# A change to a kernel

A Trainium2 kernel in Tile for eight cores. Each change is traced through the code before it is run; then its result is given, and at the end why.

## The reference

~~~python
import numpy as np
import jax
import jax.numpy as jnp
def _softmax(x, axis=-1):
    return jax.nn.softmax(x, axis=axis)
def _gelu(x):
    return jax.nn.gelu(x, approximate=True)
def _silu(x):
    return jax.nn.silu(x)
def _sigmoid(x):
    return jax.nn.sigmoid(x)
def _layernorm(x, axis=-1, eps=1e-05):
    m = jnp.mean(x, axis=axis, keepdims=True)
    v = jnp.var(x, axis=axis, keepdims=True)
    return (x - m) / jnp.sqrt(v + eps)
def _scatter_add(tgt, idx, src, axis=0):
    return tgt.at[idx].add(src)
def _segment_sum(src, seg, n):
    return jax.ops.segment_sum(src, seg, n)
kernel_name = 'mk_seq_preln_d1_jaxref_r8_c86fb0'
def setup_float32(seed: int=0):
    np.random.seed(seed)
    _w = jnp.asarray
    def _L0_attn_setup():
        import jax, jax.numpy as jnp
        import numpy as np
        NUM_HEAD = 32
        NUM_KV = 8
        HIDDEN = 512
        HEAD_DIM = HIDDEN // NUM_HEAD
        KV_DIM = HEAD_DIM * NUM_KV
        key = jax.random.key(0)
        ks = jax.random.split(key, 5)
        bs, seq = (2, 256)
        scale = 0.02
        return {'x': jax.random.normal(ks[0], (bs, seq, HIDDEN), dtype=jnp.float32), 'w_q': jax.random.normal(ks[1], (HIDDEN, HIDDEN), dtype=jnp.float32) * scale, 'w_k': jax.random.normal(ks[2], (HIDDEN, KV_DIM), dtype=jnp.float32) * scale, 'w_v': jax.random.normal(ks[3], (HIDDEN, KV_DIM), dtype=jnp.float32) * scale, 'w_o': jax.random.normal(ks[4], (HIDDEN, HIDDEN), dtype=jnp.float32) * scale}
    _L0_attn_in = _L0_attn_setup()
    def _L0_ffn_setup():
        import jax, jax.numpy as jnp
        import numpy as np
        D_MODEL = 512
        D_HIDDEN = 1376
        RANK = 16
        BATCH, SEQ = (2, 256)
        def _matmul_lora(x, w, a, b, scale=1.0):
            out = jnp.einsum('bsd,hd->bsh', x, w)
            out = out + jnp.einsum('bsr,hr->bsh', jnp.einsum('bsd,rd->bsr', x, a), b) * scale
            return out
        key = jax.random.key(0)
        ks = jax.random.split(key, 10)
        s = 0.02
        return {'x': jax.random.normal(ks[0], (BATCH, SEQ, D_MODEL), jnp.float32), 'gate_w': jax.random.normal(ks[1], (D_HIDDEN, D_MODEL), jnp.float32) * s, 'up_w': jax.random.normal(ks[2], (D_HIDDEN, D_MODEL), jnp.float32) * s, 'down_w': jax.random.normal(ks[3], (D_MODEL, D_HIDDEN), jnp.float32) * s, 'gate_a': jax.random.normal(ks[4], (RANK, D_MODEL), jnp.float32) * s, 'gate_b': jax.random.normal(ks[5], (D_HIDDEN, RANK), jnp.float32) * s, 'up_a': jax.random.normal(ks[6], (RANK, D_MODEL), jnp.float32) * s, 'up_b': jax.random.normal(ks[7], (D_HIDDEN, RANK), jnp.float32) * s, 'down_a': jax.random.normal(ks[8], (RANK, D_HIDDEN), jnp.float32) * s, 'down_b': jax.random.normal(ks[9], (D_MODEL, RANK), jnp.float32) * s}
    _L0_ffn_in = _L0_ffn_setup()
    _d = {'L0_attn_x': _L0_attn_in['x'], 'L0_attn_w_q': _L0_attn_in['w_q'], 'L0_attn_w_k': _L0_attn_in['w_k'], 'L0_attn_w_v': _L0_attn_in['w_v'], 'L0_attn_w_o': _L0_attn_in['w_o'], 'L0_ffn_gate_w': _L0_ffn_in['gate_w'], 'L0_ffn_up_w': _L0_ffn_in['up_w'], 'L0_ffn_down_w': _L0_ffn_in['down_w'], 'L0_ffn_gate_a': _L0_ffn_in['gate_a'], 'L0_ffn_gate_b': _L0_ffn_in['gate_b'], 'L0_ffn_up_a': _L0_ffn_in['up_a'], 'L0_ffn_up_b': _L0_ffn_in['up_b'], 'L0_ffn_down_a': _L0_ffn_in['down_a'], 'L0_ffn_down_b': _L0_ffn_in['down_b']}
    _x0 = _d['L0_attn_x']
    _d['L0_attn_x'] = jax.random.normal(jax.random.fold_in(jax.random.key(0), 1), (2, 1024, 512), dtype=_x0.dtype)
    del _x0
    return _d
def reference_float32(L0_attn_x, L0_attn_w_q, L0_attn_w_k, L0_attn_w_v, L0_attn_w_o, L0_ffn_gate_w, L0_ffn_up_w, L0_ffn_down_w, L0_ffn_gate_a, L0_ffn_gate_b, L0_ffn_up_a, L0_ffn_up_b, L0_ffn_down_a, L0_ffn_down_b):
    def _L0_attn_ref(x, w_q, w_k, w_v, w_o):
        import jax, jax.numpy as jnp
        import numpy as np
        NUM_HEAD = 32
        NUM_KV = 8
        HIDDEN = 512
        HEAD_DIM = HIDDEN // NUM_HEAD
        KV_DIM = HEAD_DIM * NUM_KV
        bs, seq, _ = x.shape
        group = NUM_HEAD // NUM_KV
        q = (x @ w_q).reshape(bs, seq, NUM_HEAD, HEAD_DIM).transpose(0, 2, 1, 3)
        k = (x @ w_k).reshape(bs, seq, NUM_KV, HEAD_DIM).transpose(0, 2, 1, 3)
        v = (x @ w_v).reshape(bs, seq, NUM_KV, HEAD_DIM).transpose(0, 2, 1, 3)
        k = jnp.repeat(k, group, axis=1)
        v = jnp.repeat(v, group, axis=1)
        scores = jnp.einsum('bhqd,bhkd->bhqk', q, k) / jnp.sqrt(jnp.float32(HEAD_DIM))
        weights = jax.nn.softmax(scores, axis=-1)
        o = jnp.einsum('bhqk,bhkd->bhqd', weights, v)
        o = o.transpose(0, 2, 1, 3).reshape(bs, seq, HIDDEN)
        return o @ w_o
    def _L0_ffn_ref(x, gate_w, up_w, down_w, gate_a, gate_b, up_a, up_b, down_a, down_b):
        import jax, jax.numpy as jnp
        import numpy as np
        D_MODEL = 512
        D_HIDDEN = 1376
        RANK = 16
        BATCH, SEQ = (2, 256)
        def _matmul_lora(x, w, a, b, scale=1.0):
            out = jnp.einsum('bsd,hd->bsh', x, w)
            out = out + jnp.einsum('bsr,hr->bsh', jnp.einsum('bsd,rd->bsr', x, a), b) * scale
            return out
        gate = _matmul_lora(x, gate_w, gate_a, gate_b)
        up = _matmul_lora(x, up_w, up_a, up_b)
        hidden = jax.nn.silu(gate) * up
        out = _matmul_lora(hidden, down_w, down_a, down_b)
        return out
    x = L0_attn_x
    x = x + _L0_attn_ref(_layernorm(x, axis=-1), L0_attn_w_q, L0_attn_w_k, L0_attn_w_v, L0_attn_w_o)
    x = x + _L0_ffn_ref(_layernorm(x, axis=-1), L0_ffn_gate_w, L0_ffn_up_w, L0_ffn_down_w, L0_ffn_gate_a, L0_ffn_gate_b, L0_ffn_up_a, L0_ffn_up_b, L0_ffn_down_a, L0_ffn_down_b)
    return x
_drawn_inputs = setup_float32
def setup_float32(seed=0):
    import zlib
    import numpy as np
    out = dict(_drawn_inputs(seed))
    spreads = {}
    factors = {'L0_attn_w_q': 8.0,
     'L0_attn_w_k': 8.0,
     'L0_attn_w_v': 8.0,
     'L0_attn_w_o': 8.0,
     'L0_ffn_gate_a': 8.0,
     'L0_ffn_gate_b': 8.0,
     'L0_ffn_up_a': 6.394,
     'L0_ffn_up_b': 6.39,
     'L0_ffn_down_a': 6.467,
     'L0_ffn_down_b': 6.548}
    for name, (base, spread) in spreads.items():
        noise = np.random.default_rng([zlib.crc32(name.encode()), seed]).standard_normal(out[name].shape)
        drawn = base * np.exp(spread * noise) if base else spread * noise
        out[name] = jnp.asarray(drawn.astype(out[name].dtype))
    for name, factor in factors.items():
        out[name] = (out[name] * factor).astype(out[name].dtype)
    return out
def setup_inputs():
    return {k: jnp.asarray(v).astype(jnp.bfloat16) for k, v in setup_float32(0).items()}
def reference(**inputs):
    out = reference_float32(**{k: v.astype(jnp.float32) for k, v in inputs.items()})
    return jax.tree.map(lambda v: v.astype(jnp.bfloat16), out)
~~~

## The kernel

This version passes the check below.

~~~python
import concourse.bass as bass
import concourse.tile as tile
from concourse import mybir
from concourse.masks import make_identity
BF = mybir.dt.bfloat16
F32 = mybir.dt.float32
I32 = mybir.dt.int32
A = mybir.AluOpType
ACT = mybir.ActivationFunctionType
ET = mybir.EngineType
SHIFT = 60.0
EPS = 1e-5
HID = 1376
NH = 11
ALL = [list(range(8))]
def input_shard_spec():
    return {"L0_attn_x": ("core_a", None, None)}
def hoff(i):
    return min(128 * i, HID - 128)
def win(ap, dims):
    return bass.AP(ap.tensor, ap.offset, [list(ap.ap[0])] + [list(d) for d in dims])
def kernel(tc, ins, outs):
    nc = tc.nc
    x = ins["L0_attn_x"]
    out = outs[0]
    with (
        tc.sbuf_pool(name="const", bufs=1) as cp,
        tc.sbuf_pool(name="work", bufs=2) as wp,
        tc.sbuf_pool(name="pt", bufs=16) as ptp,
        tc.psum_pool(name="sps", bufs=3) as sp,
        tc.psum_pool(name="acc", bufs=1) as accp,
        tc.psum_pool(name="misc", bufs=1) as mp,
    ):
        xa = cp.tile([128, 8, 512], BF, name="xa")
        wq = cp.tile([128, 2, 4, 256], BF, name="wq")
        wk = cp.tile([128, 4, 128], BF, name="wk")
        wqp = cp.tile([128, 2, 4, 4, 128], BF, name="wqp")
        wkp = cp.tile([128, 8, 128], BF, name="wkp")
        wv = cp.tile([128, 4, 128], BF, name="wv")
        vaug = cp.tile([128, 8, 8, 32], BF, name="vaug")
        wop = cp.tile([128, 2, 2, 512], BF, name="wop")
        xnT = cp.tile([128, 4, 1024], BF, name="xnT")
        KT = cp.tile([128, 2, 1024], BF, name="KT")
        QT = cp.tile([128, 2, 2, 4, 128], BF, name="QT")
        guT = cp.tile([128, 2, 4, HID], BF, name="guT")
        dT = cp.tile([128, NH, 512], BF, name="dT")
        bw = cp.tile([128, NH, 2, 16], BF, name="bw")
        db = cp.tile([128, 4, 16], BF, name="db")
        la = cp.tile([32, 512], BF, name="la")
        da = cp.tile([16, HID], BF, name="da")
        aT = cp.tile([128, 4, 128], BF, name="aT")
        bT = cp.tile([128, HID], BF, name="bT")
        dbT = cp.tile([16, 512], BF, name="dbT")
        tz = cp.tile([128, 2, 128], BF, name="tz")
        ident = cp.tile([128, 128], BF, name="ident")
        lomask = cp.tile([128, 1], F32, name="lomask")
        wmask = cp.tile([128, 2], F32, name="wmask")
        warm = cp.tile([128, 512], BF, name="warm")
        ysb = cp.tile([128, 2, 512], BF, name="ysb")
        mv = cp.tile([128, 8, 2], F32, name="mv")
        rst = cp.tile([128, 8], F32, name="rst")
        sd = cp.tile([128, 8], F32, name="sd")
        epst = cp.tile([128, 1], F32, name="epst")
        xns = [cp.tile([128, 512], BF, name=f"xn{t}") for t in range(8)]
        def stats(dst, src):
            st = wp.tile([128, 6], F32, name="ln_st")
            nc.vector.bn_stats(st[:], src)
            nc.vector.bn_aggr(dst, st[:])
        def rsqrt_act(dst, var, n, scale=1.0):
            lg = wp.tile([128, n], F32, name="rs_lg", tag=f"rs_lg{n}")
            nc.scalar.activation(lg[:], var, ACT.Ln, bias=EPS, scale=scale)
            nc.scalar.activation(dst, lg[:], ACT.Exp, scale=-0.5)
        def normalize(eng, dst, src, m, r):
            eng.tensor_scalar(dst, src, m, r, op0=A.subtract, op1=A.mult)
        def norm_x(eng, t):
            normalize(eng, xns[t][:], xa[:, t, :], mv[:, t, 0:1], rst[:, t : t + 1])
        def pe_transpose(src, dst, pool, tag):
            tp = pool.tile([128, 4, 128], BF, name="tp", tag=tag)
            for kc in range(4):
                nc.tensor.transpose(tp[:, kc, :], src[:, kc * 128 : (kc + 1) * 128], ident[:])
            nc.vector.tensor_copy(dst, tp[:])
        def k_out(kp, s, lo, w):
            kh = wp.tile([128, 512], BF, name="kh")
            nc.vector.tensor_copy(kh[:, 0:w], kp)
            nc.vector.scalar_tensor_tensor(KT[:, s, lo : lo + w], kh[:, 0:w], lomask[:], kp, op0=A.mult, op1=A.add)
        def proj_k(s, lo, w, pool, tag):
            kp = pool.tile([128, w], F32, name="kp", tag=tag)
            for kc in range(4):
                nc.tensor.matmul(
                    kp[:], lhsT=wkp[:, kc * 2 + s, :], rhs=xnT[:, kc, lo : lo + w], start=kc == 0, stop=kc == 3
                )
            k_out(kp[:], s, lo, w)
        def proj_kv(kt, vts, pool, tag):
            kp = pool.tile([128, 1 + len(vts), 128], F32, name="kvp", tag=tag)
            for kc in range(4):
                nc.tensor.matmul(
                    kp[:, 0, :], lhsT=wkp[:, kc * 2, :], rhs=xnT[:, kc, kt * 128 : kt * 128 + 128],
                    start=kc == 0, stop=kc == 3,
                )
            for i, t in enumerate(vts):
                for kc in range(4):
                    nc.tensor.matmul(
                        kp[:, 1 + i, :], lhsT=xnT[:, kc, t * 128 : t * 128 + 128], rhs=wv[:, kc, :],
                        start=kc == 0, stop=kc == 3,
                    )
            k_out(kp[:, 0, :], 0, kt * 128, 128)
            for i, t in enumerate(vts):
                nc.vector.tensor_copy(vaug[:, t, :, 0:16], kp[:, 1 + i, :].rearrange("p (h d) -> p h d", h=8))
        def proj_q(c, s, js, pool, tag):
            qp = pool.tile([128, len(js), 128], F32, name="qp", tag=tag)
            for i, j in enumerate(js):
                for kc in range(4):
                    nc.tensor.matmul(
                        qp[:, i, :], lhsT=wqp[:, s, kc, j, :],
                        rhs=xnT[:, kc, c * 128 : (c + 1) * 128], start=kc == 0, stop=kc == 3,
                    )
            nc.vector.tensor_copy(QT[:, c, s, js[0] : js[-1] + 1], qp[:])
        steps = [(c, s, t) for c in range(2) for s in range(2) for t in (0, 1, 3, 2, 4, 5, 6, 7)]
        sq, pts, accs = {}, {}, {}
        oT = [cp.tile([128, 2, 2, 128], BF, name=f"oT{c}") for c in range(2)]
        def emit_s(i):
            c, s, t = steps[i]
            for p in range(2):
                sps = sp.tile([128, 2, 512], F32, name="sps", tag="s")
                for k in range(2):
                    g = 2 * p + k
                    nc.tensor.matmul(
                        sps[:, k, :], lhsT=KT[32 * g : 32 * g + 32, s, t * 128 : (t + 1) * 128],
                        rhs=QT[32 * g : 32 * g + 32, c, s].rearrange("p j q -> p (j q)"),
                        start=True, stop=True,
                    )
                sq[i, p] = sps
        def emit_exp(i, p):
            pt = ptp.tile([128, 2, 512], BF, name="pt")
            nc.scalar.activation(pt[:], sq.pop((i, p))[:], ACT.Exp, bias=-SHIFT, scale=0.25)
            pts[i, p] = pt
        def emit_pv(i):
            c, s, t = steps[i]
            if i % 8 == 0:
                accs[c, s] = accp.tile([128, 512], F32, name="acc")
            acc = accs[c, s]
            for p in range(2):
                pt = pts.pop((i, p))
                for k in range(2):
                    g = 2 * p + k
                    nc.tensor.matmul(
                        acc[32 * g : 32 * g + 32, :], lhsT=vaug[:, t, 4 * s + g, :], rhs=pt[:, k, :],
                        start=i % 8 == 0, stop=i % 8 == 7,
                    )
            if i % 8 == 7:
                finish_set(c, s)
        def finish_set(c, s):
            acc = accs.pop((c, s))
            t1 = wp.tile([128, 16, 32], F32, name="t1")
            nc.vector.transpose(t1[:].rearrange("p b r -> p (b r)"), acc[:])
            rl = wp.tile([128, 16], F32, name="rl")
            nc.vector.tensor_scalar(rl[:], t1[:, :, 16], 1e-30, None, op0=A.max)
            nc.vector.reciprocal(rl[:], rl[:])
            t2 = wp.tile([128, 2, 4, 2, 16], BF, name="t2")
            nc.vector.tensor_tensor(
                t2[:].rearrange("p a b e d -> p a e b d"),
                t1[:, :, 0:16].rearrange("p (a e b) d -> p a e b d", a=2, e=2),
                rl[:].rearrange("p (a e b) -> p a e b", a=2, e=2).unsqueeze(4).to_broadcast([128, 2, 2, 4, 16]),
                op=A.mult,
            )
            nc.vector.transpose(
                oT[c][:, s].rearrange("p a q -> p (a q)"), t2[:].rearrange("p a b e d -> p (a b e d)")
            )
        def lora_1():
            tb = mp.tile([32, 8, 128], BF, name="tb", tag="m")
            for i in range(8):
                nc.tensor.transpose(tb[:, i, :], bw[:, i].rearrange("p w r -> p (w r)"), ident[:])
            nc.vector.tensor_copy(bT[0:32, 0:1024], tb[:].rearrange("p a b -> p (a b)"))
        def lora_2():
            tb = mp.tile([128, 8, 128], BF, name="tb2", tag="m")
            for i in range(3):
                nc.tensor.transpose(tb[0:32, i, :], bw[:, 8 + i].rearrange("p w r -> p (w r)"), ident[:])
            for i in range(4):
                nc.tensor.transpose(tb[0:16, 3 + i, :], db[:, i, :], ident[:])
            for kc in range(4):
                nc.tensor.transpose(
                    tb[:, 7, kc * 32 : kc * 32 + 32], la[:, kc * 128 : kc * 128 + 128], ident[0:32, 0:32]
                )
            nc.vector.tensor_copy(dbT[:], tb[0:16, 3:7, :].rearrange("p a b -> p (a b)"))
            nc.vector.tensor_copy(bT[0:32, 1024:1280], tb[0:32, 0:2, :].rearrange("p a b -> p (a b)"))
            nc.vector.tensor_copy(bT[0:32, HID - 128 : HID], tb[0:32, 2, :])
            nc.vector.tensor_copy(aT[:, :, 0:32], tb[:, 7, :].rearrange("p (a b) -> p a b", a=4))
        def fold_d(i):
            ps = mp.tile([128, 512], F32, name="fps", tag="m")
            nc.tensor.matmul(ps[:], lhsT=da[:, hoff(i) : hoff(i) + 128], rhs=dbT[:], start=True, stop=True)
            nc.vector.tensor_tensor(dT[:, i, :], ps[:], dT[:, i, :], op=A.add)
            if i == NH - 1:
                nc.vector.memset(dT[0:32, i, :], 0.0)
        x1 = [cp.tile([128, 512], F32, name=f"x1_{c}") for c in range(2)]
        x2T = [cp.tile([128, 4, 128], BF, name=f"x2T_{c}") for c in range(2)]
        hT = [cp.tile([128, NH, 128], BF, name=f"hT_{c}") for c in range(2)]
        m2 = cp.tile([128, 2, 2], F32, name="m2")
        r2 = cp.tile([128, 2], F32, name="r2")
        x2n = [cp.tile([128, 512], BF, name=f"x2n{c}") for c in range(2)]
        yps = {}
        def oproj(c, sets, pool, tag):
            if 0 in sets:
                yps[c] = pool.tile([128, 512], F32, name="yp", tag=tag)
            for s in sets:
                for a in range(2):
                    nc.tensor.matmul(
                        yps[c][:], lhsT=oT[c][:, s, a, :], rhs=wop[:, s, a, :],
                        start=s == 0 and a == 0, stop=s == 1 and a == 1,
                    )
        def ln2(c):
            st = wp.tile([128, 2, 6], F32, name="ln2_st")
            for h in range(2):
                hs = slice(h * 256, h * 256 + 256)
                nc.vector.tensor_tensor(x1[c][:, hs], yps[c][:, hs], xa[:, c, hs], op=A.add)
                nc.vector.bn_stats(st[:, h, :], x1[c][:, hs])
            nc.vector.bn_aggr(m2[:, c, :], st[:].rearrange("p a b -> p (a b)"))
        def ln2_b(c):
            rsqrt_act(r2[:, c : c + 1], m2[:, c, 1:2], 1)
            normalize(nc.vector, x2n[c][:], x1[c][:], m2[:, c, 0:1], r2[:, c : c + 1])
        def lora_t(c, pool, tag):
            tp = pool.tile([128, 128], F32, name="tl", tag=tag)
            for kc in range(4):
                nc.tensor.matmul(tp[:], lhsT=aT[:, kc, :], rhs=x2T[c][:, kc, :], start=kc == 0, stop=kc == 3)
            for w in range(2):
                nc.vector.tensor_scalar(tz[:, w, :], tp[:], wmask[:, w : w + 1], None, op0=A.mult)
        def gate_up(c, ps, w, lo, n):
            for i in range(n):
                hs = slice(hoff(lo + i), hoff(lo + i) + 128)
                for kc in range(4):
                    nc.tensor.matmul(
                        ps[:, i, :], lhsT=guT[:, w, kc, hs], rhs=x2T[c][:, kc, :], start=kc == 0, stop=False
                    )
                nc.tensor.matmul(ps[:, i, :], lhsT=bT[:, hs], rhs=tz[:, w, :], start=False, stop=True)
        gS = cp.tile([128, NH, 128], BF, name="gS")
        uS = cp.tile([128, NH, 128], BF, name="uS")
        gps = {}
        def gu_slow(c, w, lo, half):
            n = min(4, NH - lo)
            if half == 0:
                gps[0] = mp.tile([128, 4, 128], F32, name="gups", tag="m")
            ps = gps[0]
            gate_up(c, ps[:, 2 * half : 2 * half + 2, :], w, lo + 2 * half, min(2, n - 2 * half))
            if half == 1:
                nc.vector.tensor_copy((gS, uS)[w][:, lo : lo + n, :], ps[:, 0:n])
        dps = {}
        def down(c, pool, tag):
            dps[c] = pool.tile([128, 512], F32, name="dps", tag=tag)
            for i in range(NH):
                nc.tensor.matmul(dps[c][:], lhsT=hT[c][:, i, :], rhs=dT[:, i, :], start=i == 0, stop=i == NH - 1)
        def y_out(c):
            nc.vector.tensor_tensor(ysb[:, c, :], dps[c][:], x1[c][:], op=A.add)
        ov = out.rearrange("b (r c p) d -> c p (b r) d", r=4, c=2)
        def gather(c):
            every = cp.tile([128, 8, 512], BF, name=f"every{c}")
            with tc.collective(replica_groups=ALL, shared_outs=[every[:]], sems=1) as cc:
                (recv,) = cc.sems
                cc.remote_dma_broadcast_einops(every[:], ysb[:, c, :], remote_sem=recv, repeat="R p f -> S p R f")
                cc.wait_inc(recv, 16, acquire=[every[:]])
            nc.sync.dma_start(out=ov[c], in_=every[:])
        def warm_up(n):
            ps = sp.tile([128, 2, 512], F32, name="wps", tag="s")
            for k in range(n):
                nc.tensor.matmul(ps[:, k % 2, :], lhsT=warm[:, 0:128], rhs=warm[:], start=True, stop=True)
        with tc.manual_schedule(engines={ET.PE, ET.Activation, ET.DVE, ET.Pool, ET.SP}):
            pid = nc.sync.partition_id()
            def load_x(i, t0, n):
                src = x[0, bass.ds(((pid + i) % 4) * 256 + t0 * 128, n * 128), :]
                nc.sync.dma_start(
                    out=xa[:, 2 * i + t0 : 2 * i + t0 + n, :], in_=src.rearrange("(t p) d -> p t d", p=128)
                )
            wq_s = ins["L0_attn_w_q"].rearrange("(c p) (s n) -> p s c n", p=128, s=2)
            nc.scalar.preload_act_table_set("natural_log_exp_and_others")
            nc.scalar.dma_start(out=wk[:], in_=ins["L0_attn_w_k"].rearrange("(c p) n -> p c n", p=128))
            load_x(0, 0, 1)
            nc.sync.dma_start(out=wq[:, 0], in_=wq_s[:, 0])
            load_x(0, 1, 1)
            load_x(1, 0, 2)
            nc.sync.dma_start(out=wv[:], in_=ins["L0_attn_w_v"].rearrange("(c p) n -> p c n", p=128))
            load_x(2, 0, 2)
            load_x(3, 0, 2)
            nc.sync.dma_start(out=wq[:, 1], in_=wq_s[:, 1])
            nc.sync.dma_start(out=db[:], in_=ins["L0_ffn_down_b"].rearrange("(c p) r -> p c r", p=128))
            nc.sync.dma_start(out=da[:], in_=ins["L0_ffn_down_a"][:, :])
            for w, k in enumerate(("L0_ffn_gate_b", "L0_ffn_up_b")):
                nc.sync.dma_start(out=bw[:, 0:10, w, :], in_=ins[k][0:1280, :].rearrange("(n p) r -> p n r", p=128))
                nc.sync.dma_start(out=bw[:, 10, w, :], in_=ins[k][HID - 128 : HID, :])
            nc.sync.dma_start(out=la[0:16, :], in_=ins["L0_ffn_gate_a"][:, :])
            nc.sync.dma_start(out=la[16:32, :], in_=ins["L0_ffn_up_a"][:, :])
            nc.vector.memset(warm[:], 0.0)
            make_identity(nc, ident[:])
            nc.gpsimd.memset(vaug[:].rearrange("p a b c -> p (a b c)").bitcast(F32), 1.0019378662109375)
            warm_up(9)
            def pad_q(eng, s, js):
                for j in js:
                    for d in range(2):
                        eng.tensor_copy(
                            wqp[:, s, :, j].rearrange("p c (g d r) -> p c g d r", g=4, d=2)[:, :, :, d],
                            wq[:, s].rearrange("p c (g j r) -> p c g j r", g=4, j=4)[:, :, :, j],
                        )
            nc.vector.tensor_reduce(
                lomask[:], ident[:].rearrange("p (g d r) -> p g d r", g=4, d=2)[:, :, 1, :],
                axis=mybir.AxisListType.XY, op=A.add,
            )
            nc.vector.tensor_scalar(lomask[:], lomask[:], -1.0, None, op0=A.mult)
            nc.vector.tensor_reduce(
                wmask[:], ident[:, 0:32].rearrange("p (w r) -> p w r", w=2), axis=mybir.AxisListType.X, op=A.add
            )
            for d in range(2):
                nc.vector.tensor_copy(
                    wkp[:].rearrange("p m (g d r) -> p m g d r", g=4, d=2)[:, :, :, d],
                    wk[:].rearrange("p c (s g r) -> p (c s) g r", s=2, g=4),
                )
            pad_q(nc.gpsimd, 0, [1, 2, 3])
            stats(mv[:, 0, :], xa[:, 0, :])
            rsqrt_act(rst[:, 0:1], mv[:, 0, 1:2], 1)
            pad_q(nc.vector, 0, [0])
            norm_x(nc.vector, 0)
            M = (mp, "m")
            AC = (accp, "acc")
            pe_transpose(xns[0], xnT[:, :, 0:128], *M)
            stats(mv[:, 1, :], xa[:, 1, :])
            rsqrt_act(rst[:, 1:2], mv[:, 1, 1:2], 1)
            proj_k(0, 0, 128, *AC)
            qp = sp.tile([128, 2, 512], F32, name="qp", tag="s")
            for j in range(4):
                for kc in range(4):
                    nc.tensor.matmul(
                        qp[:, j // 2, (j % 2) * 128 : (j % 2) * 128 + 128], lhsT=wqp[:, 0, kc, j, :],
                        rhs=xnT[:, kc, 0:128], start=kc == 0, stop=kc == 3,
                    )
            jk = wp.tile([128, 512], BF, name="jk")
            s3 = cp.tile([128, 3], F32, name="s3")
            nc.scalar.activation(jk[:], xa[:, 3, :], ACT.Identity, accum_out=s3[:, 0:1])
            nc.gpsimd.tensor_scalar(s3[:, 1:2], s3[:, 0:1], -1.0 / 512, None, op0=A.mult)
            norm_x(nc.vector, 1)
            nc.scalar.activation(QT[:, 0, 0, 0:2].rearrange("p j q -> p (j q)"), qp[:, 0, 0:256], ACT.Identity)
            nc.vector.tensor_copy(QT[:, 0, 0, 2:4].rearrange("p j q -> p (j q)"), qp[:, 1, 0:256])
            pe_transpose(xns[1], xnT[:, :, 128:256], *M)
            emit_s(0)
            nc.scalar.activation(jk[:], xa[:, 3, :], ACT.Square, bias=s3[:, 1:2], accum_out=s3[:, 2:3])
            rsqrt_act(rst[:, 3:4], s3[:, 2:3], 1, scale=1.0 / 512)
            emit_exp(0, 0)
            nc.vector.tensor_scalar(xns[3][:], xa[:, 3, :], s3[:, 1:2], rst[:, 3:4], op0=A.add, op1=A.mult)
            stats(mv[:, 2, :], xa[:, 2, :])
            proj_kv(1, [1, 0], *AC)
            pe_transpose(xns[3], xnT[:, :, 3 * 128 : 4 * 128], *M)
            rsqrt_act(rst[:, 2:3], mv[:, 2, 1:2], 1)
            emit_exp(0, 1)
            fa, fb = {}, {}
            def put(i, *fs):
                fb.setdefault(i, []).extend(fs)
            def puta(i, *fs):
                fa.setdefault(i, []).extend(fs)
            def tr_x(t, pool, tag):
                pe_transpose(xns[t], xnT[:, :, t * 128 : (t + 1) * 128], pool, tag)
            def tr_dma(t):
                nc.sync.dma_start_transpose(out=xnT[:, :, t * 128 : (t + 1) * 128], in_=xns[t][:])
            def k1(u):
                proj_k(1, u * 512, 512, *M)
            def st(t):
                stats(mv[:, t, :], xa[:, t, :])
            def rs(t):
                rsqrt_act(rst[:, t : t + 2], mv[:, t : t + 2, 1], 2)
            def misc_loads():
                wo_v = ins["L0_attn_w_o"].rearrange("(s g a r) n -> g r s a n", s=2, g=4, a=2)
                for g in range(4):
                    for s in range(2):
                        nc.sync.dma_start(out=wop[32 * g : 32 * g + 32, s], in_=wo_v[g, :, s])
                nc.sync.dma_start_transpose(out=dT[:, 0:10, :], in_=ins["L0_ffn_down_w"][:, 0:1280])
                nc.sync.dma_start_transpose(out=dT[:, 10:11, :], in_=ins["L0_ffn_down_w"][:, HID - 128 : HID])
                for w, k in enumerate(("L0_ffn_gate_w", "L0_ffn_up_w")):
                    nc.sync.dma_start_transpose(out=guT[:, w], in_=ins[k][:, :])
            def late_pool():
                pad_q(nc.gpsimd, 1, [0, 1, 2, 3])
                nc.gpsimd.memset(bT[:], 0.0)
                nc.gpsimd.memset(aT[:], 0.0)
            L = lambda f, *a: (lambda: f(*a))
            nx = lambda t: L(norm_x, nc.vector, t)
            Q4 = [0, 1, 2, 3]
            norm_x(nc.vector, 2)
            put(0, L(proj_kv, 3, [3], *AC), L(tr_x, 2, *M), L(proj_kv, 2, [2], *AC), L(st, 4), late_pool)
            put(1, L(st, 5), L(rs, 4), nx(4), nx(5), L(tr_x, 4, *M), L(tr_x, 5, *AC))
            put(2, L(proj_kv, 4, [4], *M), L(proj_kv, 5, [5], *AC), L(st, 6), L(st, 7), L(rs, 6))
            put(3, nx(6), nx(7), L(tr_x, 6, *M), L(tr_x, 7, *AC), misc_loads)
            put(4, L(proj_kv, 6, [6], *M), L(proj_kv, 7, [7], *AC))
            put(5, L(k1, 0))
            put(6, L(proj_q, 0, 1, Q4, *M))
            put(7, L(k1, 1))
            put(8, lora_2)
            put(9, lora_1)
            for k in range(NH):
                (puta if k % 2 == 0 else put)(10 + k // 2, L(fold_d, k))
            put(13, L(proj_q, 1, 0, Q4, *M))
            put(16, L(proj_q, 1, 1, Q4, *M))
            put(18, L(oproj, 0, (0, 1), *M), L(ln2, 0))
            put(19, L(ln2_b, 0))
            put(20, L(pe_transpose, x2n[0], x2T[0][:], *M), L(lora_t, 0, *M))
            for k in range(12):
                put(20 + k, L(gu_slow, 0, k // 2 % 2, (k // 4) * 4, k % 2))
            n = len(steps)
            pv = 0
            for i in range(n):
                if i > 0:
                    emit_exp(i, 0)
                    emit_exp(i, 1)
                if i + 1 < n:
                    emit_s(i + 1)
                for f in fa.get(i, []):
                    f()
                for _ in range(2):
                    if i >= 5 and pv < i:
                        emit_pv(pv)
                        pv += 1
                for f in fb.get(i, []):
                    f()
            emit_pv(n - 1)
            oproj(1, (0,), *AC)
            sgA = cp.tile([128, NH, 128], BF, name="sgA")
            nc.scalar.activation(sgA[:], gS[:], ACT.Silu)
            nc.gpsimd.tensor_tensor(hT[0][:], sgA[:], uS[:], op=A.mult)
            warm_up(4)
            oproj(1, (1,), *AC)
            nc.scalar.preload_act_table_set("natural_log_exp_and_others")
            ln2(1)
            ln2_b(1)
            down(0, sp, "s")
            pe_transpose(x2n[1], x2T[1][:], mp, "m")
            lora_t(1, *M)
            y_out(0)
            gather(0)
            nc.scalar.preload_act_table(ACT.Silu)
            for lo in range(0, NH, 4):
                m = min(4, NH - lo)
                ps = sp.tile([128, 2, 4, 128], F32, name="gups", tag="s")
                gate_up(1, ps[:, 0], 0, lo, m)
                gate_up(1, ps[:, 1], 1, lo, m)
                sg = wp.tile([128, 4, 128], F32, name="sg")
                nc.scalar.activation(sg[:, 0:m], ps[:, 0, 0:m], ACT.Silu)
                nc.vector.tensor_tensor(hT[1][:, lo : lo + m], sg[:, 0:m], ps[:, 1, 0:m], op=A.mult)
            down(1, sp, "s")
            y_out(1)
            gather(1)
~~~

## The check

Each version is built for the chip and then run in the instruction-level simulator with its race detector on. The run must end, and the outputs must be finite and agree with the reference within bounds. A version can fail by a data race, a semaphore race, a deadlock, NaN or inf, wrong values, a read of memory that it has not written, or a refusal by the build. The simulator fills memory that was never written with NaN and refuses most reads of bytes that still belong to an earlier tile. Tile gives a tile its slot at its first write; tiles of one tag take their slots in the order in which the code first writes them, while other ready work may be reordered; a deadlock over slots is found when the kernel is built.

## Change 1, to the kernel above

~~~diff
--- before.py
+++ after.py
@@ -9,6 +9,7 @@
 ACT = mybir.ActivationFunctionType
 ET = mybir.EngineType
 SHIFT = 60.0
+LO, HI = 1e-26, 1e30
 EPS = 1e-5
 HID = 1376
 NH = 11
@@ -47,20 +48,21 @@
         bw = cp.tile([128, NH, 2, 16], BF, name="bw")
         db = cp.tile([128, 4, 16], BF, name="db")
         la = cp.tile([32, 512], BF, name="la")
-        da = cp.tile([16, HID], BF, name="da")
+        da = cp.tile([128, HID], BF, name="da")
         aT = cp.tile([128, 4, 128], BF, name="aT")
         bT = cp.tile([128, HID], BF, name="bT")
-        dbT = cp.tile([16, 512], BF, name="dbT")
+        dbT = cp.tile([128, 512], BF, name="dbT")
         tz = cp.tile([128, 2, 128], BF, name="tz")
         ident = cp.tile([128, 128], BF, name="ident")
         lomask = cp.tile([128, 1], F32, name="lomask")
         wmask = cp.tile([128, 2], F32, name="wmask")
+        lall = cp.tile([128, 4, 16], F32, name="lall")
+        ones = cp.tile([128, 1], BF, name="ones")
         warm = cp.tile([128, 512], BF, name="warm")
         ysb = cp.tile([128, 2, 512], BF, name="ysb")
         mv = cp.tile([128, 8, 2], F32, name="mv")
         rst = cp.tile([128, 8], F32, name="rst")
-        sd = cp.tile([128, 8], F32, name="sd")
-        epst = cp.tile([128, 1], F32, name="epst")
+        nb = cp.tile([128, 8], F32, name="nb")
         xns = [cp.tile([128, 512], BF, name=f"xn{t}") for t in range(8)]
         def stats(dst, src):
             st = wp.tile([128, 6], F32, name="ln_st")
@@ -72,8 +74,12 @@
             nc.scalar.activation(dst, lg[:], ACT.Exp, scale=-0.5)
         def normalize(eng, dst, src, m, r):
             eng.tensor_scalar(dst, src, m, r, op0=A.subtract, op1=A.mult)
+        def neg_bias(t, n):
+            nc.vector.scalar_tensor_tensor(
+                nb[:, t : t + n], mv[:, t : t + n, 0], -1.0, rst[:, t : t + n], op0=A.mult, op1=A.mult
+            )
         def norm_x(eng, t):
-            normalize(eng, xns[t][:], xa[:, t, :], mv[:, t, 0:1], rst[:, t : t + 1])
+            eng.tensor_scalar(xns[t][:], xa[:, t, :], rst[:, t : t + 1], nb[:, t : t + 1], op0=A.mult, op1=A.add)
         def pe_transpose(src, dst, pool, tag):
             tp = pool.tile([128, 4, 128], BF, name="tp", tag=tag)
             for kc in range(4):
@@ -90,22 +96,17 @@
                     kp[:], lhsT=wkp[:, kc * 2 + s, :], rhs=xnT[:, kc, lo : lo + w], start=kc == 0, stop=kc == 3
                 )
             k_out(kp[:], s, lo, w)
-        def proj_kv(kt, vts, pool, tag):
-            kp = pool.tile([128, 1 + len(vts), 128], F32, name="kvp", tag=tag)
-            for kc in range(4):
-                nc.tensor.matmul(
-                    kp[:, 0, :], lhsT=wkp[:, kc * 2, :], rhs=xnT[:, kc, kt * 128 : kt * 128 + 128],
-                    start=kc == 0, stop=kc == 3,
-                )
-            for i, t in enumerate(vts):
+        def proj_v(t0, pool, tag):
+            vp = pool.tile([128, 4, 128], F32, name="vp", tag=tag)
+            for i in range(4):
                 for kc in range(4):
                     nc.tensor.matmul(
-                        kp[:, 1 + i, :], lhsT=xnT[:, kc, t * 128 : t * 128 + 128], rhs=wv[:, kc, :],
+                        vp[:, i, :], lhsT=xnT[:, kc, (t0 + i) * 128 : (t0 + i + 1) * 128], rhs=wv[:, kc, :],
                         start=kc == 0, stop=kc == 3,
                     )
-            k_out(kp[:, 0, :], 0, kt * 128, 128)
-            for i, t in enumerate(vts):
-                nc.vector.tensor_copy(vaug[:, t, :, 0:16], kp[:, 1 + i, :].rearrange("p (h d) -> p h d", h=8))
+            nc.vector.tensor_copy(
+                vaug[:, t0 : t0 + 4, :, 0:16], vp[:].rearrange("p t (h d) -> p t h d", h=8)
+            )
         def proj_q(c, s, js, pool, tag):
             qp = pool.tile([128, len(js), 128], F32, name="qp", tag=tag)
             for i, j in enumerate(js):
@@ -115,13 +116,18 @@
                         rhs=xnT[:, kc, c * 128 : (c + 1) * 128], start=kc == 0, stop=kc == 3,
                     )
             nc.vector.tensor_copy(QT[:, c, s, js[0] : js[-1] + 1], qp[:])
-        steps = [(c, s, t) for c in range(2) for s in range(2) for t in (0, 1, 3, 2, 4, 5, 6, 7)]
+        steps = [(c, s, t) for c in range(2) for s in range(2) for t in range(8)]
         sq, pts, accs = {}, {}, {}
         oT = [cp.tile([128, 2, 2, 128], BF, name=f"oT{c}") for c in range(2)]
+        def keep_warm(ps, n):
+            for k in range(n):
+                nc.tensor.matmul(ps[:, k % 2, :], lhsT=warm[:, 0:128], rhs=warm[:], start=True, stop=True)
         def emit_s(i):
             c, s, t = steps[i]
             for p in range(2):
                 sps = sp.tile([128, 2, 512], F32, name="sps", tag="s")
+                if p == 0 and 1 <= i <= 5:
+                    keep_warm(sps, 3)
                 for k in range(2):
                     g = 2 * p + k
                     nc.tensor.matmul(
@@ -156,6 +162,7 @@
             rl = wp.tile([128, 16], F32, name="rl")
             nc.vector.tensor_scalar(rl[:], t1[:, :, 16], 1e-30, None, op0=A.max)
             nc.vector.reciprocal(rl[:], rl[:])
+            nc.vector.tensor_copy(lall[:, 2 * c + s, :], t1[:, :, 16])
             t2 = wp.tile([128, 2, 4, 2, 16], BF, name="t2")
             nc.vector.tensor_tensor(
                 t2[:].rearrange("p a b e d -> p a e b d"),
@@ -166,6 +173,66 @@
             nc.vector.transpose(
                 oT[c][:, s].rearrange("p a q -> p (a q)"), t2[:].rearrange("p a b e d -> p (a b e d)")
             )
+        def unsafe_flag():
+            ok = wp.tile([128, 64], F32, name="ok")
+            cnt = wp.tile([128, 1], F32, name="cnt")
+            cnb = wp.tile([128, 1], BF, name="cnb")
+            flag = cp.tile([1, 1], I32, name="flag")
+            lv = lall[:].rearrange("p a b -> p (a b)")
+            nc.vector.tensor_scalar(ok[:], lv, LO, None, op0=A.is_ge)
+            nc.vector.scalar_tensor_tensor(ok[:], lv, HI, ok[:], op0=A.is_le, op1=A.mult, accum_out=cnt[:])
+            nc.vector.tensor_copy(cnb[:], cnt[:])
+            tot = mp.tile([1, 1], F32, name="tot", tag="m")
+            nc.tensor.matmul(tot[:], lhsT=cnb[:], rhs=ones[:], start=True, stop=True)
+            nc.vector.tensor_scalar(flag[:], tot[:], 128.0 * 64 - 0.5, None, op0=A.is_lt)
+            return nc.values_load(flag[0:1, 0:1], min_val=0, max_val=1)
+        def exact_attention(c):
+            W = 128
+            acc = accp.tile([128, 512], F32, name="acc")
+            li = wp.tile([128, 32], F32, name="li")
+            for s in range(2):
+                for g in range(4):
+                    for j in range(4):
+                        a, e = j // 2, j % 2
+                        col = (((s * 2 + a) * 4 + g) * 2 + e) * 16
+                        ps = sp.tile([128, 2, 512], F32, name="xs", tag="s")
+                        for h in range(2):
+                            nc.tensor.matmul(
+                                ps[0:W, h, :], lhsT=QT[32 * g : 32 * g + 32, c, s, j, :],
+                                rhs=KT[32 * g : 32 * g + 32, s, h * 512 : h * 512 + 512], start=True, stop=True,
+                            )
+                        nm = wp.tile([128, 1], F32, name="nm")
+                        nc.vector.tensor_reduce(
+                            nm[0:W], ps[0:W].rearrange("p a b -> p (a b)"), axis=mybir.AxisListType.X, op=A.max
+                        )
+                        nc.vector.tensor_scalar(nm[0:W], nm[0:W], -0.25, None, op0=A.mult)
+                        pr = ptp.tile([128, 2, 512], BF, name="pt")
+                        nc.scalar.activation(
+                            pr[0:W], ps[0:W], ACT.Exp, bias=nm[0:W], scale=0.25,
+                            accum_out=li[0:W, col // 16 : col // 16 + 1],
+                        )
+                        tp = mp.tile([128, 8, 128], BF, name="xtp", tag="m")
+                        prv = pr[:].rearrange("p a b -> p (a b)")
+                        for t in range(8):
+                            nc.tensor.transpose(tp[:, t, 0:W], prv[0:W, t * 128 : t * 128 + 128], ident[0:W, 0:W])
+                        pT = ptp.tile([128, 2, 512], BF, name="pt")
+                        pTv = pT[:].rearrange("p a b -> p (a b)").rearrange("p (t q) -> p t q", t=8)
+                        nc.vector.tensor_copy(pTv[:, :, 0:W], tp[:, :, 0:W])
+                        for t in range(8):
+                            nc.tensor.matmul(
+                                acc[0:W, col : col + 16], lhsT=pTv[:, t, 0:W], rhs=vaug[:, t, 4 * s + g, 0:16],
+                                start=t == 0, stop=t == 7,
+                            )
+            nc.vector.reciprocal(li[0:W], li[0:W])
+            ob = wp.tile([128, 512], BF, name="ob")
+            nc.vector.tensor_tensor(
+                ob[0:W].rearrange("p (h d) -> p h d", d=16), acc[0:W].rearrange("p (h d) -> p h d", d=16),
+                li[0:W].unsqueeze(2).to_broadcast([W, 32, 16]), op=A.mult,
+            )
+            to = mp.tile([128, 4, W], BF, name="xto", tag="m")
+            for k in range(4):
+                nc.tensor.transpose(to[:, k, :], ob[0:W, k * 128 : k * 128 + 128], ident[0:W, 0:W])
+            nc.vector.tensor_copy(oT[c][:].rearrange("p s a q -> p (s a) q"), to[:])
         def lora_1():
             tb = mp.tile([32, 8, 128], BF, name="tb", tag="m")
             for i in range(8):
@@ -181,7 +248,7 @@
                 nc.tensor.transpose(
                     tb[:, 7, kc * 32 : kc * 32 + 32], la[:, kc * 128 : kc * 128 + 128], ident[0:32, 0:32]
                 )
-            nc.vector.tensor_copy(dbT[:], tb[0:16, 3:7, :].rearrange("p a b -> p (a b)"))
+            nc.vector.tensor_copy(dbT[0:16, :], tb[0:16, 3:7, :].rearrange("p a b -> p (a b)"))
             nc.vector.tensor_copy(bT[0:32, 1024:1280], tb[0:32, 0:2, :].rearrange("p a b -> p (a b)"))
             nc.vector.tensor_copy(bT[0:32, HID - 128 : HID], tb[0:32, 2, :])
             nc.vector.tensor_copy(aT[:, :, 0:32], tb[:, 7, :].rearrange("p (a b) -> p a b", a=4))
@@ -262,6 +329,7 @@
             for k in range(n):
                 nc.tensor.matmul(ps[:, k % 2, :], lhsT=warm[:, 0:128], rhs=warm[:], start=True, stop=True)
         with tc.manual_schedule(engines={ET.PE, ET.Activation, ET.DVE, ET.Pool, ET.SP}):
+            nc.gpsimd.memset(da[:], 0.0)
             pid = nc.sync.partition_id()
             def load_x(i, t0, n):
                 src = x[0, bass.ds(((pid + i) % 4) * 256 + t0 * 128, n * 128), :]
@@ -280,13 +348,14 @@
             load_x(3, 0, 2)
             nc.sync.dma_start(out=wq[:, 1], in_=wq_s[:, 1])
             nc.sync.dma_start(out=db[:], in_=ins["L0_ffn_down_b"].rearrange("(c p) r -> p c r", p=128))
-            nc.sync.dma_start(out=da[:], in_=ins["L0_ffn_down_a"][:, :])
+            nc.sync.dma_start(out=da[0:16, :], in_=ins["L0_ffn_down_a"][:, :])
             for w, k in enumerate(("L0_ffn_gate_b", "L0_ffn_up_b")):
                 nc.sync.dma_start(out=bw[:, 0:10, w, :], in_=ins[k][0:1280, :].rearrange("(n p) r -> p n r", p=128))
                 nc.sync.dma_start(out=bw[:, 10, w, :], in_=ins[k][HID - 128 : HID, :])
             nc.sync.dma_start(out=la[0:16, :], in_=ins["L0_ffn_gate_a"][:, :])
             nc.sync.dma_start(out=la[16:32, :], in_=ins["L0_ffn_up_a"][:, :])
             nc.vector.memset(warm[:], 0.0)
+            nc.vector.memset(ones[:], 1.0)
             make_identity(nc, ident[:])
             nc.gpsimd.memset(vaug[:].rearrange("p a b c -> p (a b c)").bitcast(F32), 1.0019378662109375)
             warm_up(9)
@@ -314,38 +383,41 @@
             stats(mv[:, 0, :], xa[:, 0, :])
             rsqrt_act(rst[:, 0:1], mv[:, 0, 1:2], 1)
             pad_q(nc.vector, 0, [0])
-            norm_x(nc.vector, 0)
+            normalize(nc.vector, xns[0][:], xa[:, 0, :], mv[:, 0, 0:1], rst[:, 0:1])
             M = (mp, "m")
             AC = (accp, "acc")
+            jk = wp.tile([128, 512], BF, name="jk")
+            s3 = cp.tile([128, 3, 2], F32, name="s3")
+            for t in (1, 0):
+                nc.scalar.activation(jk[:], xa[:, 2 + t, :], ACT.Identity, accum_out=s3[:, 0, t : t + 1])
+            nc.gpsimd.tensor_scalar(s3[:, 1, :], s3[:, 0, :], -1.0 / 512, None, op0=A.mult)
             pe_transpose(xns[0], xnT[:, :, 0:128], *M)
             stats(mv[:, 1, :], xa[:, 1, :])
-            rsqrt_act(rst[:, 1:2], mv[:, 1, 1:2], 1)
+            nc.scalar.activation(jk[:], xa[:, 3, :], ACT.Square, bias=s3[:, 1, 1:2], accum_out=s3[:, 2, 1:2])
             proj_k(0, 0, 128, *AC)
-            qp = sp.tile([128, 2, 512], F32, name="qp", tag="s")
+            qp = [sp.tile([128, 2, 512], F32, name="qp", tag="s") for _ in range(2)]
             for j in range(4):
                 for kc in range(4):
                     nc.tensor.matmul(
-                        qp[:, j // 2, (j % 2) * 128 : (j % 2) * 128 + 128], lhsT=wqp[:, 0, kc, j, :],
+                        qp[j // 2][:, 0, (j % 2) * 128 : (j % 2) * 128 + 128], lhsT=wqp[:, 0, kc, j, :],
                         rhs=xnT[:, kc, 0:128], start=kc == 0, stop=kc == 3,
                     )
-            jk = wp.tile([128, 512], BF, name="jk")
-            s3 = cp.tile([128, 3], F32, name="s3")
-            nc.scalar.activation(jk[:], xa[:, 3, :], ACT.Identity, accum_out=s3[:, 0:1])
-            nc.gpsimd.tensor_scalar(s3[:, 1:2], s3[:, 0:1], -1.0 / 512, None, op0=A.mult)
-            norm_x(nc.vector, 1)
-            nc.scalar.activation(QT[:, 0, 0, 0:2].rearrange("p j q -> p (j q)"), qp[:, 0, 0:256], ACT.Identity)
-            nc.vector.tensor_copy(QT[:, 0, 0, 2:4].rearrange("p j q -> p (j q)"), qp[:, 1, 0:256])
+            nc.scalar.activation(QT[:, 0, 0, 0:2].rearrange("p j q -> p (j q)"), qp[0][:, 0, 0:256], ACT.Identity)
+            nc.vector.tensor_copy(QT[:, 0, 0, 2:4].rearrange("p j q -> p (j q)"), qp[1][:, 0, 0:256])
+            rsqrt_act(rst[:, 1:2], mv[:, 1, 1:2], 1)
+            stats(mv[:, 4, :], xa[:, 4, :])
+            emit_s(0)
+            emit_exp(0, 0)
+            nc.scalar.activation(jk[:], xa[:, 2, :], ACT.Square, bias=s3[:, 1, 0:1], accum_out=s3[:, 2, 0:1])
+            rsqrt_act(rst[:, 2:4], s3[:, 2, :], 2, scale=1.0 / 512)
+            emit_exp(0, 1)
+            normalize(nc.vector, xns[1][:], xa[:, 1, :], mv[:, 1, 0:1], rst[:, 1:2])
             pe_transpose(xns[1], xnT[:, :, 128:256], *M)
-            emit_s(0)
-            nc.scalar.activation(jk[:], xa[:, 3, :], ACT.Square, bias=s3[:, 1:2], accum_out=s3[:, 2:3])
-            rsqrt_act(rst[:, 3:4], s3[:, 2:3], 1, scale=1.0 / 512)
-            emit_exp(0, 0)
-            nc.vector.tensor_scalar(xns[3][:], xa[:, 3, :], s3[:, 1:2], rst[:, 3:4], op0=A.add, op1=A.mult)
-            stats(mv[:, 2, :], xa[:, 2, :])
-            proj_kv(1, [1, 0], *AC)
-            pe_transpose(xns[3], xnT[:, :, 3 * 128 : 4 * 128], *M)
-            rsqrt_act(rst[:, 2:3], mv[:, 2, 1:2], 1)
-            emit_exp(0, 1)
+            proj_k(0, 128, 128, *AC)
+            nc.gpsimd.tensor_tensor(nb[:, 2:4], s3[:, 1, :], rst[:, 2:4], op=A.mult)
+            norm_x(nc.gpsimd, 3)
+            norm_x(nc.vector, 2)
+            stats(mv[:, 5, :], xa[:, 5, :])
             fa, fb = {}, {}
             def put(i, *fs):
                 fb.setdefault(i, []).extend(fs)
@@ -353,8 +425,6 @@
                 fa.setdefault(i, []).extend(fs)
             def tr_x(t, pool, tag):
                 pe_transpose(xns[t], xnT[:, :, t * 128 : (t + 1) * 128], pool, tag)
-            def tr_dma(t):
-                nc.sync.dma_start_transpose(out=xnT[:, :, t * 128 : (t + 1) * 128], in_=xns[t][:])
             def k1(u):
                 proj_k(1, u * 512, 512, *M)
             def st(t):
@@ -372,36 +442,48 @@
                     nc.sync.dma_start_transpose(out=guT[:, w], in_=ins[k][:, :])
             def late_pool():
                 pad_q(nc.gpsimd, 1, [0, 1, 2, 3])
+                nc.gpsimd.memset(dbT[:], 0.0)
                 nc.gpsimd.memset(bT[:], 0.0)
                 nc.gpsimd.memset(aT[:], 0.0)
             L = lambda f, *a: (lambda: f(*a))
-            nx = lambda t: L(norm_x, nc.vector, t)
             Q4 = [0, 1, 2, 3]
-            norm_x(nc.vector, 2)
-            put(0, L(proj_kv, 3, [3], *AC), L(tr_x, 2, *M), L(proj_kv, 2, [2], *AC), L(st, 4), late_pool)
-            put(1, L(st, 5), L(rs, 4), nx(4), nx(5), L(tr_x, 4, *M), L(tr_x, 5, *AC))
-            put(2, L(proj_kv, 4, [4], *M), L(proj_kv, 5, [5], *AC), L(st, 6), L(st, 7), L(rs, 6))
-            put(3, nx(6), nx(7), L(tr_x, 6, *M), L(tr_x, 7, *AC), misc_loads)
-            put(4, L(proj_kv, 6, [6], *M), L(proj_kv, 7, [7], *AC))
+            def k_pair(t, pool, tag):
+                proj_k(0, t * 128, 256, pool, tag)
+            def norms(t):
+                neg_bias(t, 2)
+                norm_x(nc.gpsimd, t)
+                norm_x(nc.vector, t + 1)
+            fm = {}
+            put(0, L(tr_x, 2, *M), L(tr_x, 3, *AC), L(k_pair, 2, *M))
+            fm[1] = L(rs, 4)
+            put(1, L(norms, 4), L(tr_x, 5, *AC), L(st, 6), L(tr_x, 4, *M), L(k_pair, 4, *AC), L(st, 7))
+            fm[3] = L(rs, 6)
+            put(2, L(proj_v, 0, *M))
+            put(3, L(norms, 6), late_pool, L(tr_x, 7, *AC), L(tr_x, 6, *M), L(k_pair, 6, *AC))
+            put(3, misc_loads)
+            put(4, L(proj_v, 4, *M))
             put(5, L(k1, 0))
             put(6, L(proj_q, 0, 1, Q4, *M))
             put(7, L(k1, 1))
             put(8, lora_2)
-            put(9, lora_1)
+            put(9, L(proj_q, 1, 0, Q4, *M))
+            put(10, lora_1)
             for k in range(NH):
-                (puta if k % 2 == 0 else put)(10 + k // 2, L(fold_d, k))
-            put(13, L(proj_q, 1, 0, Q4, *M))
-            put(16, L(proj_q, 1, 1, Q4, *M))
+                (puta if k % 2 == 0 else put)(11 + k // 2, L(fold_d, k))
+            put(17, L(proj_q, 1, 1, Q4, *M))
             put(18, L(oproj, 0, (0, 1), *M), L(ln2, 0))
             put(19, L(ln2_b, 0))
-            put(20, L(pe_transpose, x2n[0], x2T[0][:], *M), L(lora_t, 0, *M))
+            puta(20, L(pe_transpose, x2n[0], x2T[0][:], *M))
+            put(20, L(lora_t, 0, *M))
             for k in range(12):
-                put(20 + k, L(gu_slow, 0, k // 2 % 2, (k // 4) * 4, k % 2))
+                put(min(21 + k, 31), L(gu_slow, 0, k // 2 % 2, (k // 4) * 4, k % 2))
             n = len(steps)
             pv = 0
             for i in range(n):
                 if i > 0:
                     emit_exp(i, 0)
+                    if i in fm:
+                        fm[i]()
                     emit_exp(i, 1)
                 if i + 1 < n:
                     emit_s(i + 1)
@@ -414,6 +496,17 @@
                 for f in fb.get(i, []):
                     f()
             emit_pv(n - 1)
+            unsafe = unsafe_flag()
+            with tc.If(unsafe > 0):
+                exact_attention(0)
+                exact_attention(1)
+                oproj(0, (0, 1), *M)
+                ln2(0)
+                ln2_b(0)
+                pe_transpose(x2n[0], x2T[0][:], *M)
+                lora_t(0, *M)
+                for k in range(12):
+                    gu_slow(0, k // 2 % 2, (k // 4) * 4, k % 2)
             oproj(1, (0,), *AC)
             sgA = cp.tile([128, NH, 128], BF, name="sgA")
             nc.scalar.activation(sgA[:], gS[:], ACT.Silu)
~~~

### Trace

1. Hunks in order.
- Constants `LO, HI`.
- `da`, `dbT` become 128 partitions. New `lall`, `ones`, `nb`; `sd`, `epst` go.
- `neg_bias` is added, and `norm_x` becomes `x*rst + nb`.
- `proj_kv` becomes `proj_v` (one bank, four V tiles). The step order is t = 0..7.
- `keep_warm` adds matmuls into tag "s" tiles for steps 1 to 5.
- `finish_set` copies row sums to `lall`; `unsafe_flag` and `exact_attention` are new.
- `lora_2` writes `dbT[0:16]`. Memsets for `da`, `ones`, `dbT` are added.
- The prologue has an `s3` of shape [128,3,2] and two `qp` tiles. The put table is new.
- A `tc.If` block follows the last PV.

2. Space. The large const tiles come to about 144,600 bytes per partition, with `guT` 22016, `dT` 11264 and two `every` 16384 among them. `pt` takes 16 × 2048 = 32768, and the work tags at two buffers about 17,000. The total is near 195,000 against about 208 KiB = 212,992. PSUM is 3 × 2 + 1 + 1 = 8 banks. `vp` is 4·128·4 = 2048 bytes, `xtp` 8·128·2 = 2048, `xto` 1024, `tot` 4. All fit one bank.

3. Zero padding of the fold. `nc.gpsimd.memset(da[:], 0.0)` precedes the DMA into `da[0:16, :]`; Tile orders that overlap. `dbT` is zeroed in `late_pool` at `put(3...)`, and rows 0:16 are written by `lora_2` at 8. `fold_d` starts at 11 and contracts 128 rows: 16 real ones, and 112 of 0·0. Neither operand holds unwritten bytes.

4. Statistics for tiles 2 and 3. The sums go to `s3[:, 0, t]` with source `xa[:, 2 + t, :]`. Pool writes `s3[:, 1, :]` = −mean. The Squares fill `s3[:, 2, 1]` and `s3[:, 2, 0]`, both before `rsqrt_act(rst[:, 2:4], s3[:, 2, :], 2, scale=1.0 / 512)`. Then `nb[:, 2:4]` = −mean·rstd, and `norm_x` gives (x − mean)·rstd. Is an unwritten `nb` or `mv` column read? `nb[:, 0:2]` is not, since tiles 0 and 1 use `normalize`. `mv[:, 2:4]` is not, since `neg_bias` runs only for 4 and 6. Closed. The Pool operands are all SBUF, so the rule that GpSimd has no PSUM access is kept.

5. Who writes K before each score matmul?
- `emit_s(0)` reads KT 0:128, from `proj_k(0, 0, 128)`.
- `emit_s(1)`, at i = 0, reads 128:256, from `proj_k(0, 128, 128, *AC)` before the loop.
- `emit_s(2)` and `emit_s(3)` use `k_pair(2)`, columns 256:512, at fb[0].
- `emit_s(4)`, at i = 3, uses `k_pair(4)` at fb[1]; `emit_s(6)`, at i = 5, uses `k_pair(6)` at fb[3].
- `emit_s(8)`, at i = 7, uses `k1(0)` from 5 and `QT[:,0,1]` from 6. `emit_s(12)`, at i = 11, uses `k1(1)` from 7.
- `emit_s(16)`, at i = 15, uses `proj_q(1,0)` from 9; `emit_s(24)`, at i = 23, uses `proj_q(1,1)` from 17.

All precede. `wqp[:, 1]` comes from `late_pool` at 3, ahead of 6.

6. Who writes V? `proj_v(0)` at 2 reads xnT tiles 0..3, and `proj_v(4)` at 4 reads 4..7, after `tr_x` 4..7 at 1 and 3. The first `emit_pv` is at i = 5. The view `vp[:].rearrange("p t (h d) -> p t h d", h=8)` matches `vaug[:, t0 : t0 + 4, :, 0:16]`.

7. The norm chain. `rs(4)`, as `fm[1]`, needs mv 4 and 5: both `stats` come before the loop. `norms(4)` follows at fb[1]. `st` 6 and 7 run at fb[1], `rs(6)` at i = 3 and `norms(6)` at fb[3]. Every producer is earlier in code.

8. Slots of tag "s". First writes: wps 0, qp0 1, qp1 2, s(0,0) 0, s(0,1) 1, s(1,0) 2, s(1,1) 0. s(0,1) waits for ACT's copy of qp0, s(1,0) for DVE's copy of qp1, and s(1,1) for `emit_exp(0, 0)`. All are issued before the loop. In general s(i+1,0) reuses the slot of s(i−1,1), and s(i+1,1) that of s(i,0), whose exp is issued just before. Does an in-order engine close a cycle? ACT's Square waits for Pool's −mean, which waits only for ACT's earlier Identities. DVE's `norm_x(nc.vector, 2)` waits for Pool's `nb`, which waits for ACT after exp(0,0), and that needs only earlier PE and DVE work. No cycle.

9. `keep_warm(sps, 3)` writes halves 0, 1, 0, then the true score matmuls write both halves with `start=True`. Could a late warm write land over the scores? The Trainium skill's TensorE page states that matmuls start and complete in program order. Its PSUM page warns of different row tiles of one tiling mode in one bank; the warm matmul instead covers all 128 rows, so it shares the score matmul's rows. The values are replaced, not added to, because `start=True` overwrites.

10. Single-buffer tags. Between the two halves of a `gu_slow` pair (21/22, ..., both at 31 for the last), no other "m" tile is made: folds end at 16, `oproj` and `ln2` are at 18, the transpose and `lora_t` at 20. With `min(21 + k, 31)`, k = 10 and 11 append in order. `acc` set 2 first writes at i = 9, after `finish_set(0,0)` at i = 8; PV 15 falls at i = 16, ahead of `oproj` at 18. `pt` peaks at 12 tiles, at i = 5, of 16.

11. The flag. `lall` gets 16 columns in each of four `finish_set` calls, so all 64 are written. Scores/4 have a deviation near 13, so row maxima lie well above 0 and below 129. Sums thus lie within 1e-26 (about e^-60) and 1e30 (about e^69). Counts of 64 are exact in bf16, the total is 8192, and 8192 < 8191.5 is false, so the flag is 0. If `accum_out` on this instruction did not add, the flag would be 1 and the branch would run, so the branch must be right too.

12. The branch. `ps` takes two 512-column matmuls in separate banks. Column `(((s*2+a)*4+g)*2+e)*16` orders ob as (s, a, g, e, d), and transposing 128-column blocks gives partition 32g+16e+d and block s·2+a. The normal path's `oT` uses the same layout, with j = 2a+e. `acc` groups run one after another, and `start` clears bits, not data, so finished columns survive. All 32 columns of `li` are written before the reciprocal. Then `x1[0]`, `x2T[0]`, `gS` and `uS` are rebuilt before the tail, where `sgA` reads `gS`. Either path ends right.

13. The control flow. `flag` is written by DVE and read by `values_load`, and the branch is the same for all engines of a core. The collective `gather` lies outside it. How the builder balances slots and semaphores over an untaken `If` in a manual schedule is not in the printed lines; Tile's conditional blocks are meant for this, so no failure follows.

14. Weighing. No fault is certain on any schedule. The riskiest new access is the conditional rebuild of `gS`, `uS` and `oT` ahead of the tail; it is closed by its place before `oproj(1, (0,), *AC)` and by the flag of 0. For K the line is `proj_k(0, 128, 128, *AC)` ahead of the loop. The remaining doubt is a refusal by the build around the `If`. The forecast is that the version passes.

Verdict before the run: it passes the check (chance of passing: 77 in 100).

### Result

The version passed the check.

## Why change 1 passed

A near version gave wrong values:

~~~text
AssertionError: relative error 6.158002e-01 > 2e-2
assert 0.6158002195957374 < 0.02
~~~

From that version to this one (the hunks that bear on the fault; 6 others are left out):

~~~diff
--- before.py
+++ after.py
@@ -266,4 +330,5 @@
                 nc.tensor.matmul(ps[:, k % 2, :], lhsT=warm[:, 0:128], rhs=warm[:], start=True, stop=True)
         with tc.manual_schedule(engines={ET.PE, ET.Activation, ET.DVE, ET.Pool, ET.SP}):
+            nc.gpsimd.memset(da[:], 0.0)
             pid = nc.sync.partition_id()
             def load_x(i, t0, n):
@@ -291,8 +356,7 @@
             nc.sync.dma_start(out=la[16:32, :], in_=ins["L0_ffn_up_a"][:, :])
             nc.vector.memset(warm[:], 0.0)
+            nc.vector.memset(ones[:], 1.0)
             make_identity(nc, ident[:])
             nc.gpsimd.memset(vaug[:].rearrange("p a b c -> p (a b c)").bitcast(F32), 1.0019378662109375)
-            nc.gpsimd.memset(da[:], 0.0)
-            nc.gpsimd.memset(dbT[:], 0.0)
             warm_up(9)
             def pad_q(eng, s, js):
~~~

The easiest place to break was the zero padding of `da`, now 128 partitions deep. The fold contracts all of them (`lhsT=da[:, hoff(i) : hoff(i) + 128]`), but `nc.sync.dma_start(out=da[0:16, :], ...)` fills only 16. Rows 16 to 127 therefore need a finite fill, here zeros, and rows 0 to 15 must keep the load. The memset covers the whole tile, so it must come first in code. `nc.gpsimd.memset(da[:], 0.0)` as the first statement of the schedule does that, and Tile orders the overlapping writes in code order.

In the near version the same memset stood after the `da` load, beside `make_identity`. The tracked order is then load, then zero: all of `da` is 0, every `fold_d` adds 0 to `dT`, and the down LoRA term vanishes. The values stay finite and no race is reported. By the setup factors one element of that term has deviation about 4 × 0.129 × 0.131 = 0.068, against 0.02 for `down_w`, so an error of 6.158002e-01 is plausible. The message names no buffer.

The other differences explain it less well. `dbT` is zeroed before `lora_2` in both versions, and the kernel before the change passes without the flag or the branch. The rule comes from Tile's dependency tracking and the code.

On a chip. No chip run of this version is shown, and a pass in the simulator leaves that open.

The trace in hindsight. Step 3 decided it: "precedes the DMA into `da[0:16, :]`" is the fact the near version lacks. Step 14 nevertheless ranks the conditional rebuild as riskiest, names `proj_k(0, 128, 128, *AC)` for K and the `If` as the remaining doubt, and leaves `da` out.

Step 8 is false in "which waits only for ACT's earlier Identities": Pool is in order, so −mean also stands behind `pad_q(nc.gpsimd, 0, [1, 2, 3])`, which needs the `wq` load. Its "needs only earlier PE and DVE work" is also too narrow: the scores behind `emit_exp(0, 0)` read the half of `QT` that ACT itself copies, and the Square after it reads Pool's −mean. All of these come earlier in code, so no cycle follows.

Step 9's claim about shared rows is an inference. Step 11's score range is an estimate, and step 13 leans on the builder.

The pass settles that the build accepts the `If` and that no race or deadlock is reported. It does not show whether the branch ran, nor its values if taken.

To carry over. When a tile is widened for zero padding and a whole-tile memset is added, check that the memset comes in code before every partial load or copy into that tile; placed later, it is ordered after the data and erases it without a race.
